# A change to a kernel

A Trainium2 kernel in Tile. Each change is traced through the code before it is run; then its result is given, and at the end why.

## The inputs

From the reference program:

~~~python
kernel_name = 'mk_recurrent_d1_jaxref_r2_9a3359'
_drawn_inputs = setup_inputs
def setup_inputs(seed: int=0):
    np.random.seed(seed)
    _w = jnp.asarray
    def _L0_attn_setup():
        import jax, jax.numpy as jnp
        import numpy as np
        D_MODEL = 512
        N_HEADS = 16
        D_K = D_MODEL // N_HEADS
        WINDOW = 256
        NEG_INF = -1e+30
        key = jax.random.key(seed)
        ks = jax.random.split(key, 9)
        d = D_MODEL
        scale = 0.02
        return {'x': jax.random.normal(ks[0], (1, 1024, d), dtype=jnp.float32), 'Wq': jax.random.normal(ks[1], (d, d), dtype=jnp.float32) * scale, 'bq': jax.random.normal(ks[2], (d,), dtype=jnp.float32) * scale, 'Wk': jax.random.normal(ks[3], (d, d), dtype=jnp.float32) * scale, 'bk': jax.random.normal(ks[4], (d,), dtype=jnp.float32) * scale, 'Wv': jax.random.normal(ks[5], (d, d), dtype=jnp.float32) * scale, 'bv': jax.random.normal(ks[6], (d,), dtype=jnp.float32) * scale, 'Wo': jax.random.normal(ks[7], (d, d), dtype=jnp.float32) * scale, 'bo': jax.random.normal(ks[8], (d,), dtype=jnp.float32) * scale}
    _L0_attn_in = _L0_attn_setup()
    def _L0_ffn_setup():
        import jax, jax.numpy as jnp
        import numpy as np
        MAX_VAL = 100.0
        key = jax.random.key(seed)
        k1, k2, k3 = jax.random.split(key, 3)
        B, S, D_IN, D_OUT = (4, 4096, 512, 512)
        x = jax.random.normal(k1, (B, S, D_IN), dtype=jnp.float32)
        weights = jax.random.normal(k2, (D_OUT, D_IN), dtype=jnp.float32)
        scale = jnp.ones((D_OUT,), dtype=jnp.float32)
        bias = jax.random.normal(k3, (D_OUT,), dtype=jnp.float32)
        return {'x': x, 'weights': weights, 'scale': scale, 'bias': bias}
    _L0_ffn_in = _L0_ffn_setup()
    _d = {'L0_attn_x': _L0_attn_in['x'], 'L0_attn_Wq': _L0_attn_in['Wq'], 'L0_attn_bq': _L0_attn_in['bq'], 'L0_attn_Wk': _L0_attn_in['Wk'], 'L0_attn_bk': _L0_attn_in['bk'], 'L0_attn_Wv': _L0_attn_in['Wv'], 'L0_attn_bv': _L0_attn_in['bv'], 'L0_attn_Wo': _L0_attn_in['Wo'], 'L0_attn_bo': _L0_attn_in['bo'], 'L0_ffn_weights': _L0_ffn_in['weights'], 'L0_ffn_scale': _L0_ffn_in['scale'], 'L0_ffn_bias': _L0_ffn_in['bias']}
    _x0 = _d['L0_attn_x']
    _d['L0_attn_x'] = jax.random.normal(jax.random.fold_in(jax.random.key(seed), 1), (8, 1024, 512), dtype=_x0.dtype)
    del _x0
    return _d
def setup_inputs(seed=0):
    import zlib
    import numpy as np
    out = dict(_drawn_inputs(seed))
    spreads = {'L0_ffn_scale': (1.0, 0.2)}
    factors = {'L0_attn_bq': 22.212, 'L0_attn_bk': 64.0, 'L0_ffn_bias': 3.253}
    for name, (base, spread) in spreads.items():
        noise = np.random.default_rng([zlib.crc32(name.encode()), seed]).standard_normal(out[name].shape)
        drawn = base * np.exp(spread * noise) if base else spread * noise
        out[name] = jnp.asarray(drawn.astype(out[name].dtype))
    for name, factor in factors.items():
        out[name] = (out[name] * factor).astype(out[name].dtype)
    return out
~~~

## The kernel

This version passes the check below.

~~~python
import math
from contextlib import ExitStack
import concourse.bass as bass
import concourse.tile as tile
from concourse import mybir
from concourse.masks import make_identity
from concourse._compat import with_exitstack
F32 = mybir.dt.float32
BF16 = mybir.dt.bfloat16
AF = mybir.ActivationFunctionType
ALU = mybir.AluOpType
AX = mybir.AxisListType
P = 128
B = 8
L = 1024
D = 512
H = 16
DK = D // H
WINDOW = 256
NT = L // P
NC = D // P
NH = P // DK
HALF = 512
EPS = 1e-5
MAX_VAL = 100.0
MASKED = -1e30
LOWEST = -3.0e38
SCALE = 1.0 / math.sqrt(DK)
NW = L // WINDOW
MT = P // NW
assert MT == 32 and DK == 32 and NW == 4
S_QUADS = [
    [(4, 0, 512)],
    [(5, 0, 512)],
    [(6, 0, 512)],
    [(7, 0, 512)],
    [(7, 512, 1024)],
    [(4, 512, 640), (6, 512, 896)],
    [(5, 512, 768), (1, 0, 256)],
    [(3, 0, 512)],
    [(0, 0, 128), (2, 0, 384)],
]
T_QUADS = [
    [(1, 0, 0)],
    [(1, 1, 0)],
    [(1, 2, 0)],
    [(1, 3, 0)],
    [(1, 4, 0)],
    [(1, 5, 128), (1, 7, 384)],
    [(1, 6, 256), (0, 2, 256)],
    [(0, 0, 0)],
    [(0, 1, 128), (0, 3, 384)],
]
NQ = len(T_QUADS)
assert NQ == len(S_QUADS)
FIRST = {1: 0, 0: 6}
LAST = {1: 6, 0: 8}
TOTAL = {1: 0, 0: 7}
@with_exitstack
def tile_gated_window_attention(
    ctx: ExitStack,
    tc: tile.TileContext,
    x: bass.AP,
    wq: bass.AP,
    bq: bass.AP,
    wk: bass.AP,
    bk: bass.AP,
    wv: bass.AP,
    bv: bass.AP,
    wo: bass.AP,
    bo: bass.AP,
    fw: bass.AP,
    fscale: bass.AP,
    fbias: bass.AP,
    out: bass.AP,
):
    nc = tc.nc
    PSUM = bass.MemoryType.PSUM
    def pool(name, bufs, **kw):
        return ctx.enter_context(tc.tile_pool(name=name, bufs=bufs, **kw))
    const = pool("const", 1)
    xpool = pool("xpool", 4)
    xres = pool("xres", 2)
    seq = pool("seq", 2)
    vpool = pool("vpool", 16)
    qk = pool("qk", 3)
    heads = pool("heads", 4)
    probs = pool("probs", 2)
    total = pool("total", 1)
    tmp = pool("tmp", 7)
    parts = pool("parts", 1)
    rows_p = pool("rows", 2)
    small = pool("small", 4)
    spill = pool("spill", 2, space=bass.MemoryType.DRAM)
    ps_q = pool("ps_q", 1, space=PSUM)
    ps_a = pool("ps_a", 2, space=PSUM)
    ps_t = pool("ps_t", 2, space=PSUM)
    def head_rows(h):
        return slice(h * DK, (h + 1) * DK)
    def bank(name, dtype=F32, n=512):
        return ps_t.tile([P, n], dtype, tag="bank", name=name)
    def temp(name):
        return tmp.tile([P, D], F32, tag="tmp", name=name)
    def tokens(a, b, it):
        return a[b].rearrange("(w m) d -> m w d", w=NW)[it * MT : (it + 1) * MT]
    xt = {}
    def load_x(b, it):
        where, tag = (vpool, "v") if (b, it // 4) == (0, 1) else (xpool, "x")
        t = where.tile([P, D], F32, tag=tag, name=f"x_{b}_{it}")
        nc.sync.dma_start(t, tokens(x, b, it))
        xt[b, it] = t
    staged = {}
    def fetch_weight(name, src, tiles, queue):
        staged[name] = [t[:, o, :] for t in tiles for o in range(t.shape[1])]
        n = D // len(tiles)
        for i, t in enumerate(tiles):
            queue.dma_start(t, src[i * n : (i + 1) * n, :].rearrange("(o p) d -> p o d", p=P))
    def chunks(where, tag, name):
        t = where.tile([P, NC, D], F32, tag=tag, name=name)
        return [t[:, 0:2, :], t[:, 2:4, :]]
    for it in range(4):
        load_x(0, it)
    fetch_weight("wk", wk, chunks(probs, "p", "wk_st"), nc.scalar)
    bq_c = const.tile([P, NC], F32, name="bq_c")
    bk_c = const.tile([P, NC], F32, name="bk_c")
    bv_c = const.tile([P, NC], F32, name="bv_c")
    with nc.allow_non_contiguous_dma(reason="three 2 KiB bias vectors, once"):
        for t, src in ((bq_c, bq), (bk_c, bk), (bv_c, bv)):
            nc.scalar.dma_start(t, src.rearrange("(c p) -> p c", p=P))
    for it in range(4, NT):
        load_x(0, it)
    fetch_weight("wq", wq, chunks(probs, "p", "wq_st"), nc.sync)
    fetch_weight("wv", wv, chunks(total, "total1", "wv_st"), nc.sync)
    fetch_weight("fw", fw, chunks(total, "total0", "fw_st"), nc.sync)
    rows = {}
    for name, src in (("fscale", fscale), ("fbias", fbias), ("bo", bo)):
        t = const.tile([P, D], F32, name=f"{name}_r")
        nc.sync.dma_start(t, src.partition_broadcast(P))
        rows[name] = t
    fetch_weight(
        "wo", wo,
        [heads.tile([P, 1, D], F32, tag="a0", name=f"wo_st_{o}") for o in range(NC)], nc.sync,
    )
    ident = const.tile([P, P], F32, name="ident")
    make_identity(nc, ident)
    identb = const.tile([P, P], BF16, name="identb")
    nc.vector.tensor_copy(identb, ident)
    neg_half = const.tile([P, 4], F32, name="neg_half")
    nc.gpsimd.memset(neg_half, -0.5)
    ones = const.tile([P, DK], F32, name="ones")
    nc.gpsimd.memset(ones, 1.0)
    neg1 = const.tile([P, P], BF16, name="neg1")
    nc.gpsimd.memset(neg1, -1.0)
    after = const.tile([P, P], BF16, name="after")
    place_of = const.tile([P, P], BF16, name="place_of")
    stage = const.tile([P, P], F32, name="stage")
    nc.gpsimd.memset(after, 0.0)
    nc.gpsimd.memset(stage, 0.0)
    for h in range(NH):
        nc.vector.tensor_copy(
            stage[h * MT : (h + 1) * MT, :].rearrange("r (m w) -> r m w", w=NW),
            ident[h * MT : (h + 1) * MT, h * MT : (h + 1) * MT].unsqueeze(2).to_broadcast([MT, MT, NW]),
        )
        own = after[h * MT : (h + 1) * MT, :].rearrange("r (m w) -> r m w", w=NW)
        nc.gpsimd.affine_select(
            out=own, in_=own, compare_op=ALU.is_ge, fill=MASKED, base=0,
            pattern=[[-1, MT], [0, NW]], channel_multiplier=1,
        )
    nc.vector.tensor_copy(place_of, stage)
    wT = {}
    copies = [0]
    def evacuate(dst, src):
        copies[0] += 1
        if copies[0] % 2:
            nc.vector.tensor_copy(dst, src)
        else:
            nc.scalar.copy(dst, src)
    def turn_weight(name):
        def turn(c):
            if c == 0:
                wT[name] = const.tile(
                    [P, NC, D], BF16 if name == "fw" else F32, name=f"{name}T"
                )
            dst = wT[name]
            ps = bank(f"{name}T_{c}")
            for o in range(NC):
                nc.tensor.transpose(
                    ps[:, o * P : (o + 1) * P], staged[name][o][:, c * P : (c + 1) * P], ident
                )
            if name == "fw":
                sg = temp(f"sign_{c}")
                nc.vector.tensor_scalar(sg, ps, 0.0, 2.0, ALU.is_ge, ALU.mult)
                nc.vector.tensor_scalar(dst[:, c, :], sg, -1.0, None, ALU.add)
            elif name == "wo":
                nc.vector.tensor_scalar(dst[:, c, :], ps, 0.5, None, ALU.mult)
            else:
                evacuate(dst[:, c, :], ps)
        return [lambda c=c: turn(c) for c in range(NC)]
    xnT = {}
    def norm_work(b, half):
        its = range(4 * half, 4 * half + 4)
        mv, rstd, shift_by, xn = {}, {}, {}, {}
        def stats(i, it):
            if i == 0:
                mv[0] = small.tile([P, 4, 2], F32, tag="mv", name=f"mv_{b}_{half}")
            st = small.tile([P, 6], F32, tag="st", name=f"st_{b}_{it}")
            nc.vector.bn_stats(st, xt[b, it])
            nc.vector.bn_aggr(mv[0][:, i, :], st)
        def scale():
            rstd[0] = small.tile([P, 4], F32, tag="rstd", name=f"rstd_{b}_{half}")
            nc.vector.tensor_scalar(rstd[0], mv[0][:, :, 1], EPS, None, ALU.add)
            nc.gpsimd.tensor_tensor(rstd[0], rstd[0], neg_half, ALU.pow)
            if b == 0:
                return
            shift_by[0] = small.tile([P, 4], F32, tag="nmr", name=f"nmr_{b}_{half}")
            nc.gpsimd.tensor_tensor(shift_by[0], mv[0][:, :, 0], rstd[0], ALU.mult)
            nc.gpsimd.tensor_scalar(shift_by[0], shift_by[0], -1.0, None, ALU.mult)
        def normalise(i, it):
            xn[it] = temp(f"xn_{b}_{it}")
            if b == 0:
                nc.vector.tensor_scalar(
                    xn[it], xt.pop((b, it)), mv[0][:, i, 0:1], rstd[0][:, i : i + 1],
                    ALU.subtract, ALU.mult,
                )
                return
            nc.scalar.activation(
                xn[it], xt.pop((b, it)), AF.Identity,
                bias=shift_by[0][:, i : i + 1], scale=rstd[0][:, i : i + 1],
            )
        def turn(i, it):
            if (b, half) not in xnT:
                xnT[b, half] = seq.tile([P, NC, HALF], F32, tag="xnT", name=f"xnT_{b}_{half}")
            ps = bank(f"xnT_ps_{b}_{it}")
            x = xn.pop(it)
            for c in range(NC):
                nc.tensor.transpose(ps[:, c * P : (c + 1) * P], x[:, c * P : (c + 1) * P], ident)
            nc.scalar.copy(
                xnT[b, half][:, :, i * P : (i + 1) * P], ps.rearrange("p (c t) -> p c t", c=NC)
            )
        return (
            [lambda i=i, it=it: stats(i, it) for i, it in enumerate(its)],
            scale,
            [lambda i=i, it=it: normalise(i, it) for i, it in enumerate(its)],
            [lambda i=i, it=it: turn(i, it) for i, it in enumerate(its)],
        )
    def xn_cols(b, it):
        return xnT[b, it // 4][:, :, (it % 4) * P : (it % 4 + 1) * P]
    vt, qt, kt, gd = {}, {}, {}, {}
    def product(name, pairs, cost, after):
        hold = []
        def chunk(i, n, pair):
            if i == 0:
                hold.append(bank(name))
            lhsT, rhs = pair()
            for q in range(NH):
                cols = head_rows(q)
                nc.tensor.matmul(
                    hold[0][cols, :], lhsT=lhsT[:, cols], rhs=rhs,
                    start=(i == 0), stop=(i == n - 1), skip_group_check=True,
                )
            if i == n - 1:
                after(hold[0])
        n = len(pairs)
        return [(cost, lambda i=i, pair=pair: chunk(i, n, pair)) for i, pair in enumerate(pairs)]
    def values_work(b, it):
        def after(ps):
            vt[b, it] = vpool.tile([P, D], F32, tag="v", name=f"v_{b}_{it}")
            nc.scalar.copy(vt[b, it], ps)
        return product(
            f"v_ps_{b}_{it}",
            [(lambda c=c: (xn_cols(b, it)[:, c, :], wT["wv"][:, c, :])) for c in range(NC)],
            0.86,
            after,
        )
    def heads_work(b, g, half, which):
        w, bias, into = {"q": ("wq", bq_c, qt), "k": ("wk", bk_c, kt)}[which]
        def after(ps):
            if (b, g) not in into:
                into[b, g] = qk.tile([P, L], F32, tag=which, name=f"{which}_{b}_{g}")
            nc.scalar.activation(
                into[b, g][:, half * HALF : (half + 1) * HALF], ps, AF.Identity,
                bias=bias[:, g : g + 1], scale=1.0,
            )
        return product(
            f"{which}_ps_{b}_{g}_{half}",
            [
                (lambda c=c: (wT[w][:, c, g * P : (g + 1) * P], xnT[b, half][:, c, :]))
                for c in range(NC)
            ],
            0.86,
            after,
        )
    def gate_work(b, it):
        part, y, t = {}, {}, {}
        def split(k):
            if k == 0:
                for i in range(3):
                    part[i] = parts.tile([P, NC, P], BF16, tag=f"x{i}", name=f"x{i}_{b}_{it}", bufs=2)
                part["rest"] = temp(f"rest_{b}_{it}").rearrange("p (c t) -> p c t", c=NC)
            src = xn_cols(b, it) if k == 0 else part["rest"]
            nc.scalar.copy(part[k], src)
            nc.gpsimd.tensor_tensor(
                part["rest"] if k == 0 else part[2], src, part[k], ALU.subtract
            )
        def after(ps):
            y[0] = temp(f"y_{b}_{it}")
            nc.vector.tensor_tensor(y[0], ps, rows["fscale"], ALU.mult)
            nc.gpsimd.tensor_tensor(y[0], y[0], rows["fbias"], ALU.add)
            nc.gpsimd.tensor_scalar(y[0], y[0], MAX_VAL, -MAX_VAL, ALU.min, ALU.max)
        def squash():
            t[0] = temp(f"t_{b}_{it}")
            nc.scalar.activation(t[0], y[0], AF.Tanh, scale=0.5)
        def finish():
            nc.vector.scalar_tensor_tensor(t[0], t[0], 1.0, y[0], ALU.add, ALU.mult)
            if b not in gd:
                gd[b] = spill.tile([NT, P, D], F32, tag="g", name=f"g_{b}")
            nc.sync.dma_start(gd[b][it], t[0])
        main = product(
            f"y_ps_{b}_{it}",
            [(lambda i=i, c=c: (part[i][:, c, :], wT["fw"][:, c, :])) for i in range(3) for c in range(NC)],
            0.22,
            after,
        )
        return lambda: split(0), lambda: split(1), main, squash, finish
    mt = const.tile([P, NT, P], BF16, name="mt")
    nc.gpsimd.memset(mt, 0.0)
    pm = const.tile([P, 2, NT, NH], F32, name="pm")
    nc.gpsimd.memset(pm, LOWEST)
    shift = {}
    def quad(name):
        return ps_q.tile([P, NH, 512], F32, tag="quad", name=name)
    def maxima_quad(b, g, n):
        sc = quad(f"s_{b}_{g}_{n}")
        at = 0
        for i, lo, hi in S_QUADS[n]:
            own = lo <= i * P < hi
            w = hi - lo
            for h in range(NH):
                nc.tensor.matmul(
                    sc[:, h, at : at + w],
                    lhsT=qt[b, g][head_rows(h), i * P : (i + 1) * P],
                    rhs=kt[b, g][head_rows(h), lo:hi],
                    start=(at == 0),
                    stop=not own,
                    skip_group_check=True,
                )
            if own:
                for h in range(NH):
                    nc.tensor.matmul(
                        sc[:, h, at + w - P : at + w],
                        lhsT=place_of[head_rows(h), :],
                        rhs=after[head_rows(h), :],
                        start=False,
                        stop=True,
                        skip_group_check=True,
                    )
            at += w
        at = 0
        for i, lo, hi in S_QUADS[n]:
            w = hi - lo
            nc.vector.tensor_reduce(
                pm[:, 0 if lo == 0 else 1, i, :], sc[:, :, at : at + w], AX.X, ALU.max
            )
            at += w
    def shift_parts(half):
        its = slice(half * 4, half * 4 + 4)
        m = small.tile([P, 4, NH], F32, tag="m", name="m")
        nc.vector.tensor_tensor(m, pm[:, 0, its, :], pm[:, 1, its, :], ALU.max)
        piece = mt.rearrange("p i (h r) -> p i h r", h=NH)[:, its]
        nc.vector.tensor_copy(piece[:, :, :, 0], m)
        nc.vector.tensor_tensor(m, m, piece[:, :, :, 0], ALU.subtract)
        nc.vector.tensor_copy(piece[:, :, :, 1], m)
        nc.vector.tensor_tensor(piece[:, :, :, 2], m, piece[:, :, :, 1], ALU.subtract)
    def shift_rows(b, g, half):
        ps = bank(f"mT_ps_{b}_{g}_{half}", BF16)
        for i in range(4):
            nc.tensor.transpose(ps[:, i * P : (i + 1) * P], mt[:, half * 4 + i, :], identb)
        t = rows_p.tile([P, HALF], BF16, tag=f"shift{half}", name=f"shift_{b}_{g}_{half}")
        nc.scalar.copy(t, ps)
        shift[b, g, half] = t
    def segments(n):
        at, segs = 0, []
        for f, j, lo in T_QUADS[n]:
            segs.append((f, j, lo, HALF - lo, at))
            at += HALF - lo
        return segs, at
    pts = {}
    def probs_quad(b, g, n):
        segs, width = segments(n)
        sc = quad(f"t_{b}_{g}_{n}")
        for k, (f, j, lo, w, at) in enumerate(segs):
            q0 = f * HALF + lo
            for h in range(NH):
                nc.tensor.matmul(
                    sc[:, h, at : at + w],
                    lhsT=kt[b, g][head_rows(h), j * P : (j + 1) * P],
                    rhs=qt[b, g][head_rows(h), q0 : q0 + w],
                    start=(k == 0),
                    stop=False,
                    skip_group_check=True,
                )
        for f, j, lo, w, at in segs:
            if j * P >= f * HALF:
                for h in range(NH):
                    nc.tensor.matmul(
                        sc[:, h, at : at + P],
                        lhsT=after[head_rows(h), :],
                        rhs=place_of[head_rows(h), :],
                        start=False,
                        stop=False,
                        skip_group_check=True,
                    )
        for f, j, lo, w, at in segs:
            for h in range(NH):
                r = slice(h * DK, h * DK + 3)
                nc.tensor.matmul(
                    sc[:, h, at : at + w],
                    lhsT=neg1[r, :],
                    rhs=shift[b, g, f][r, lo : lo + w],
                    start=False,
                    stop=True,
                    skip_group_check=True,
                )
        into = [f for f in (0, 1) if TOTAL[f] == n]
        if into:
            pt = total.tile([P, NH, HALF], F32, tag=f"total{into[0]}", name=f"p_{b}_{g}_{n}")
        else:
            pt = probs.tile([P, NH, HALF], F32, tag="p", name=f"p_{b}_{g}_{n}")
        nc.scalar.activation(pt[:, :, :width], sc[:, :, :width], AF.Exp, scale=SCALE)
        pts[b, g, n] = pt
    av = {}
    aT = {}
    def attend_quad(b, g, n):
        segs, _ = segments(n)
        for k, (f, j, lo, w, at) in enumerate(segs):
            first = n == FIRST[f]
            if first:
                av[b, g, f] = ps_a.tile([P, HALF], F32, tag="av", name=f"av_{b}_{g}_{f}")
            for h in range(NH):
                nc.tensor.matmul(
                    av[b, g, f][head_rows(h), lo : lo + w],
                    lhsT=vt[b, j][:, g * P + h * DK : g * P + (h + 1) * DK],
                    rhs=pts[b, g, n][:, h, at : at + w],
                    start=first,
                    stop=(n == LAST[f] and all(s[0] != f for s in segs[k + 1 :])),
                    skip_group_check=True,
                )
    def add_probs(b, g, n):
        def add(f, m, lo, w, at):
            t, p = pts[b, g, TOTAL[f]], pts[b, g, m]
            n_at_once = max(HALF // w, 1)
            for h in range(0, NH, n_at_once):
                hs = slice(h, h + n_at_once)
                nc.gpsimd.tensor_tensor(
                    t[:, hs, lo : lo + w], t[:, hs, lo : lo + w], p[:, hs, at : at + w], ALU.add
                )
        for f, j, lo, w, at in segments(n)[0]:
            if n > TOTAL[f]:
                add(f, n, lo, w, at)
        for f in (0, 1):
            if n == TOTAL[f]:
                for early in range(FIRST[f], n):
                    for f2, j, lo, w, at in segments(early)[0]:
                        if f2 == f:
                            add(f, early, lo, w, at)
    inv = {}
    def sum_keys(b, g, f):
        ps = bank(f"sum_{b}_{g}_{f}")
        for h in range(NH):
            nc.tensor.matmul(
                ps[head_rows(h), :],
                lhsT=ones,
                rhs=pts[b, g, TOTAL[f]][:, h, :],
                start=True,
                stop=True,
                skip_group_check=True,
            )
        inv[b, g, f] = temp(f"r_{b}_{g}_{f}")
        nc.scalar.copy(inv[b, g, f], ps)
    def invert(b, g, f, part):
        r = inv[b, g, f][:, part * P : (part + 1) * P]
        nc.vector.reciprocal(r, r)
    def normalise_heads(b, g, f, part=None):
        if part is None or part == 0:
            where, tag = (heads, f"a{f}") if b + 1 < B else (vpool, "v")
            aT[b, g, f] = where.tile([P, HALF], F32, tag=tag, name=f"aT_{b}_{g}_{f}")
        cols = slice(0, HALF) if part is None else slice(part * P, (part + 1) * P)
        nc.vector.tensor_tensor(
            aT[b, g, f][:, cols], av[b, g, f][:, cols], inv[b, g, f][:, cols], ALU.mult
        )
    back = {}
    def output_work(b, it):
        def fetch():
            g = xres.tile([P, D], F32, tag="gb", name=f"gb_{b}_{it}")
            nc.sync.dma_start(g, gd[b][it])
            xr = xres.tile([P, D], F32, tag="xb", name=f"xb_{b}_{it}")
            nc.sync.dma_start(xr, tokens(x, b, it))
            back[it] = g, xr
        def after(ps):
            gb, xr = back.pop(it)
            s = temp(f"s_{b}_{it}")
            nc.vector.tensor_tensor(s, ps, rows["bo"], ALU.add)
            nc.gpsimd.tensor_tensor(s, s, gb, ALU.mult)
            nc.gpsimd.tensor_tensor(s, s, xr, ALU.add)
            nc.sync.dma_start(tokens(out, b, it), s)
        main = product(
            f"o_ps_{b}_{it}",
            [
                (lambda g=g: (aT[b, g, it // 4][:, (it % 4) * P : (it % 4 + 1) * P], wT["wo"][:, g, :]))
                for g in range(NC)
            ],
            0.86,
            after,
        )
        return fetch, main
    def row_work():
        wide = []
        def spread():
            wide.append(temp("bvb").rearrange("p (c t) -> p c t", c=NC))
            nc.vector.tensor_copy(wide[0], bv_c.unsqueeze(2).to_broadcast([P, NC, P]))
        def after(ps):
            nc.vector.scalar_tensor_tensor(rows["bo"], rows["bo"], 0.5, ps, ALU.mult, ALU.add)
        return [(0, spread)] + product(
            "bo_ps", [(lambda c=c: (wide[0][:, c, :], wT["wo"][:, c, :])) for c in range(NC)], 0.86, after
        )
    class Block:
        def __init__(self, at, main):
            self.at, self.main, self.head, self.tail = at, main, [], []
        def work(self):
            return [(0, fn) for fn in self.head] + self.main + self.tail
    blocks = []
    def plan(b, g):
        at, more = (b, g), b + 1 < B
        def near(i, by):
            return blocks[min(max(i + by, 0), len(blocks) - 1)]
        def qk(bb, gg, half, *between):
            for i, which in enumerate("qk"):
                blocks.append(Block(at, heads_work(bb, gg, half, which)))
                if between:
                    between[i]()
        def v(it):
            blocks.append(Block(at, values_work(b + 1, it)))
        def o(it):
            fetch, main = output_work(b - 1, it)
            blocks.append(Block(at, main))
            blocks[-2].head.append(fetch)
        def gate(bb, it):
            pre0, pre1, main, squash, finish = gate_work(bb, it)
            blocks.append(Block(at, main))
            i = len(blocks) - 1
            if i < 4:
                near(i, -4).head.append(pre0)
            else:
                near(i, -4).tail.append((0, pre0))
            near(i, -1).head.append(pre1)
            later.append((i + 2, squash))
            later.append((i + 4, finish))
        def norm(half, i):
            stats, scale, normalise, turn = norm_work(b + 1, half)
            for k in range(4):
                near(i, -5 + k // 2).head.append(stats[k])
            near(i, -3).head.append(scale)
            for k in range(4):
                near(i, k // 2).head.append(normalise[k])
            for k in range(3):
                block = near(i, k + 1)
                block.main.insert(len(block.main) // 2, (0.5, turn[k]))
            near(i, 3).tail.append((0.5, turn[3]))
        n0 = len(blocks)
        if not more:
            if g < 2:
                qk(b, g + 2, 0)
                qk(b, g + 2, 1)
                for it in ((4, 5, 6, 7), (0, 1, 2, 3))[g]:
                    o(it)
            else:
                for k in range(12):
                    if k % 3 == 2:
                        gate(b, (g - 2) * 4 + k // 3)
                    else:
                        blocks.append(Block(at, [(0.3, lambda: None)]))
        elif g == 0:
            for half in range(2):
                if b == 0:
                    qk(b, 2, half, lambda: gate(0, 2 * half), lambda: gate(0, 2 * half + 1))
                    for fn in turn_weight("wo")[2 * half : 2 * half + 2]:
                        blocks.append(Block(at, [(0.5, fn)]))
                else:
                    qk(b, 2, half)
                    for it in range(4):
                        o((1 - half) * 4 + it)
            if b == 0:
                blocks.append(Block(at, row_work()))
            for it in range(4):
                blocks[n0 + 1 + it].head.append(lambda it=it: load_x(b + 1, it))
        elif g == 1:
            qk(b, 3, 0)
            gate(b, 4)
            qk(b, 3, 1, lambda: gate(b, 5), lambda: gate(b, 6))
            norm(0, n0 + 2)
            v(0)
            gate(b, 7)
            v(1)
            for it in range(4, NT):
                blocks[n0 + 3].tail.append((0, lambda it=it: load_x(b + 1, it)))
        elif g == 2:
            v(2)
            qk(b + 1, 0, 0)
            v(3)
            qk(b + 1, 0, 1)
            v(4)
            v(5)
            norm(1, n0)
        else:
            for half in range(2):
                if b + 2 < B:
                    qk(b + 1, 1, half, lambda: None, lambda: gate(b + 1, 2 * half))
                    v(6 + half)
                    gate(b + 1, 2 * half + 1)
                else:
                    qk(b + 1, 1, half)
                    v(6 + half)
    later = []
    for b in range(B):
        for g in range(NC):
            plan(b, g)
    for i, fn in later:
        if i < len(blocks):
            blocks[i].head.append(fn)
        else:
            blocks[-1].tail.append((0, fn))
    def beside(b, g):
        return [atom for block in blocks if block.at == (b, g) for atom in block.work()]
    class Beside:
        def __init__(self, work):
            self.work = list(work)
            self.cost = sum(c for c, _ in self.work)
            self.spent = 0.0
        def fill(self, share):
            while self.work and self.spent + self.work[0][0] / 2 <= share * self.cost + 1e-9:
                c, fn = self.work.pop(0)
                self.spent += c
                fn()
        def finish(self):
            self.fill(2.0)
    ctx.enter_context(tc.manual_schedule())
    norms = [norm_work(0, half) for half in range(2)]
    for stats, scale, normalise, turn in norms:
        for fn in stats + [scale]:
            fn()
        if stats is norms[0][0]:
            for k in range(4):
                normalise[k]()
                turn[k]()
            for fn in turn_weight("wk"):
                fn()
    for _, fn in heads_work(0, 0, 0, "k"):
        fn()
    for k in range(4):
        norms[1][2][k]()
        norms[1][3][k]()
    for fn in turn_weight("wq"):
        fn()
    for _, fn in heads_work(0, 0, 1, "q"):
        fn()
    start = heads_work(0, 0, 1, "k") + heads_work(0, 0, 0, "q")
    start += [(0.5, fn) for fn in turn_weight("wv")]
    for it in range(NT):
        start += values_work(0, it)
        if it == 3:
            start += [(0.5, fn) for fn in turn_weight("fw")]
    for half in range(2):
        start += heads_work(0, 1, half, "q") + heads_work(0, 1, half, "k")
    start = Beside(start)
    for n in range(NQ):
        maxima_quad(0, 0, n)
        if n == 6:
            shift_parts(1)
        if n == NQ - 1:
            shift_parts(0)
        start.fill((n + 1) / NQ)
        if n == 7:
            shift_rows(0, 0, 1)
    start.finish()
    steps = [(b, g, n) for b in range(B) for g in range(NC) for n in range(NQ)]
    side = None
    for s, (b, g, n) in enumerate(steps):
        nxt = (b, g + 1) if g + 1 < NC else (b + 1, 0)
        if nxt[0] == B:
            nxt = None
        old = None if (b, g) == (0, 0) else (b, g - 1) if g else (b - 1, NC - 1)
        if n == 0:
            side = Beside(beside(b, g))
        probs_quad(b, g, n)
        if s:
            attend_quad(*steps[s - 1])
            add_probs(*steps[s - 1])
        if n in (0, 2) and old is not None:
            end = (*old, 1 if n == 0 else 0)
            invert(*end, 2)
            invert(*end, 3)
            normalise_heads(*end)
        side.fill((n + 0.27) / NQ)
        if n == 0:
            shift_rows(b, g, 0)
        if n == 7 and nxt is not None:
            shift_rows(*nxt, 1)
        if n == LAST[1] + 2:
            sum_keys(b, g, 1)
        if n == 1 and old is not None:
            sum_keys(*old, 0)
        if nxt is not None:
            maxima_quad(*nxt, n)
            if n == 6:
                shift_parts(1)
            if n == 8:
                shift_parts(0)
        if n == LAST[1] + 2:
            invert(b, g, 1, 0)
            invert(b, g, 1, 1)
        if n == 1 and old is not None:
            invert(*old, 0, 0)
            invert(*old, 0, 1)
        if n == NQ - 1:
            side.finish()
        else:
            side.fill((n + 1) / NQ)
    b, g = B - 1, NC - 1
    attend_quad(b, g, NQ - 1)
    add_probs(b, g, NQ - 1)
    for part in (2, 3):
        invert(b, g, 1, part)
    normalise_heads(b, g, 1)
    units = {it: output_work(b, it) for it in range(NT)}
    order = (4, 5, 6, 7, 0, 1, 2, 3)
    units[4][0]()
    for i, it in enumerate(order):
        if it == 6:
            sum_keys(b, g, 0)
        if i + 1 < NT:
            units[order[i + 1]][0]()
        if it < 4:
            invert(b, g, 0, it)
            normalise_heads(b, g, 0, it)
        for _, fn in units[it][1]:
            fn()
_INS = [
    "L0_attn_x",
    "L0_attn_Wq",
    "L0_attn_bq",
    "L0_attn_Wk",
    "L0_attn_bk",
    "L0_attn_Wv",
    "L0_attn_bv",
    "L0_attn_Wo",
    "L0_attn_bo",
    "L0_ffn_weights",
    "L0_ffn_scale",
    "L0_ffn_bias",
]
_OUTS = [((B, L, D), "float32")]
def kernel(**inputs):
    import numpy as _np
    import concourse.bacc as _bacc
    import concourse.tile as _tile
    from concourse import mybir as _mybir
    from concourse.bass_utils import run_bass_kernel_spmd as _run
    nc = _bacc.Bacc("TRN2", target_bir_lowering=False, num_devices=1)
    arrays, args = {}, []
    for name in _INS:
        a = _np.ascontiguousarray(inputs[name])
        arrays[f"in_{name}_dram"] = a
        args.append(
            nc.dram_tensor(
                f"in_{name}_dram", a.shape, _mybir.dt.from_np(a.dtype), kind="ExternalInput"
            ).ap()
        )
    for i, (shape, dtype) in enumerate(_OUTS):
        dt = _mybir.dt.from_np(_np.dtype(dtype))
        args.append(nc.dram_tensor(f"out_{i}_dram", shape, dt, kind="ExternalOutput").ap())
    with _tile.TileContext(nc) as tc:
        tile_gated_window_attention(tc, *args)
    r = _run(nc, [arrays], core_ids=[0])
    got = tuple(r.results[0][f"out_{i}_dram"] for i in range(len(_OUTS)))
    return got[0]
~~~

## The check

Each version is built for the chip and then run in the instruction-level simulator with its race detector on. The run must end, and the outputs must be finite and agree with the reference within bounds. A version can fail by a data race, a semaphore race, a deadlock, NaN or inf, wrong values, a read of memory that it has not written, or a refusal by the build. The simulator fills memory that was never written with NaN and refuses most reads of bytes that still belong to an earlier tile. Tile gives a tile its slot at its first write; tiles of one tag take their slots in the order in which the code first writes them, while other ready work may be reordered; a deadlock over slots is found when the kernel is built.

## Change 1, to the kernel above

~~~diff
--- before.py
+++ after.py
@@ -82,9 +82,9 @@
     xpool = pool("xpool", 4)
     xres = pool("xres", 2)
     seq = pool("seq", 2)
-    vpool = pool("vpool", 16)
+    vpool = pool("vpool", 12)
     qk = pool("qk", 3)
-    heads = pool("heads", 4)
+    heads = pool("heads", 6)
     probs = pool("probs", 2)
     total = pool("total", 1)
     tmp = pool("tmp", 7)
@@ -167,6 +167,9 @@
             pattern=[[-1, MT], [0, NW]], channel_multiplier=1,
         )
     nc.vector.tensor_copy(place_of, stage)
+    class Work:
+        def __init__(self, cost, run, halves=None, edge=False):
+            self.cost, self.run, self.halves, self.edge = cost, run, halves, edge
     wT = {}
     copies = [0]
     def evacuate(dst, src):
@@ -248,20 +251,24 @@
     vt, qt, kt, gd = {}, {}, {}, {}
     def product(name, pairs, cost, after):
         hold = []
-        def chunk(i, n, pair):
-            if i == 0:
+        n = len(pairs)
+        def chunk(i, part=None):
+            if i == 0 and part != 1:
                 hold.append(bank(name))
-            lhsT, rhs = pair()
+            lhsT, rhs = pairs[i]()
+            at = slice(0, 512) if part is None else slice(part * 256, part * 256 + 256)
             for q in range(NH):
                 cols = head_rows(q)
                 nc.tensor.matmul(
-                    hold[0][cols, :], lhsT=lhsT[:, cols], rhs=rhs,
-                    start=(i == 0), stop=(i == n - 1), skip_group_check=True,
-                )
-            if i == n - 1:
+                    hold[0][cols, at], lhsT=lhsT[:, cols], rhs=rhs[:, at],
+                    start=(i == 0 and part != 1), stop=(i == n - 1), skip_group_check=True,
+                )
+            if i == n - 1 and part != 0:
                 after(hold[0])
-        n = len(pairs)
-        return [(cost, lambda i=i, pair=pair: chunk(i, n, pair)) for i, pair in enumerate(pairs)]
+        def work(i):
+            halves = [Work(cost / 2, lambda p=p: chunk(i, p)) for p in range(2)]
+            return Work(cost, lambda: chunk(i), halves if cost > 0.5 else None)
+        return [work(i) for i in range(n)]
     def values_work(b, it):
         def after(ps):
             vt[b, it] = vpool.tile([P, D], F32, tag="v", name=f"v_{b}_{it}")
@@ -290,7 +297,12 @@
             0.86,
             after,
         )
-    def gate_work(b, it):
+    signs = []
+    def wide_signs():
+        for c in range(NC):
+            signs.append(xpool.tile([P, D], F32, tag="x", name=f"signs_{c}"))
+            nc.gpsimd.tensor_copy(signs[c], wT["fw"][:, c, :])
+    def gate_work(b, it, plain=False):
         part, y, t = {}, {}, {}
         def split(k):
             if k == 0:
@@ -321,6 +333,14 @@
             0.22,
             after,
         )
+        if plain:
+            main = product(
+                f"y_ps_{b}_{it}",
+                [(lambda c=c: (xn_cols(b, it)[:, c, :], signs[c])) for c in range(NC)],
+                0.86,
+                after,
+            )
+            return None, None, main, squash, finish
         return lambda: split(0), lambda: split(1), main, squash, finish
     mt = const.tile([P, NT, P], BF16, name="mt")
     nc.gpsimd.memset(mt, 0.0)
@@ -482,8 +502,7 @@
         nc.vector.reciprocal(r, r)
     def normalise_heads(b, g, f, part=None):
         if part is None or part == 0:
-            where, tag = (heads, f"a{f}") if b + 1 < B else (vpool, "v")
-            aT[b, g, f] = where.tile([P, HALF], F32, tag=tag, name=f"aT_{b}_{g}_{f}")
+            aT[b, g, f] = heads.tile([P, HALF], F32, tag=f"a{f}", name=f"aT_{b}_{g}_{f}")
         cols = slice(0, HALF) if part is None else slice(part * P, (part + 1) * P)
         nc.vector.tensor_tensor(
             aT[b, g, f][:, cols], av[b, g, f][:, cols], inv[b, g, f][:, cols], ALU.mult
@@ -520,129 +539,118 @@
             nc.vector.tensor_copy(wide[0], bv_c.unsqueeze(2).to_broadcast([P, NC, P]))
         def after(ps):
             nc.vector.scalar_tensor_tensor(rows["bo"], rows["bo"], 0.5, ps, ALU.mult, ALU.add)
-        return [(0, spread)] + product(
+        return [Work(0, spread)] + product(
             "bo_ps", [(lambda c=c: (wide[0][:, c, :], wT["wo"][:, c, :])) for c in range(NC)], 0.86, after
         )
+    STEADY = (
+        "V4 G2 V5 q20 V7 G3 V6 k20 q21 G4 k21",
+        "q30 G5 k30 N0 O4 G6 q31 O5 G7 k31 O6",
+        "N1 k00' O7 V0' O0 O1 q01' O2 k01' O3",
+        "q00' V1' q11' G0' V2' k10' G1' V3' k11' q10'",
+    )
+    OPENING = (
+        "V4 G0 V5 q20 V7 G1 V6 k20 q21 k21",
+        "q30 G2 k30 G3 N0 W0 W1 G4 q31 W2 k31 G5 W3",
+        "k00' G6 N1 R G7 V0' V1' q00' q01' k01'",
+        "q11' G0' V2' k10' G1' V3' k11' q10'",
+    )
+    CLOSING = (
+        "V4 V5 q20 V7 V6 k20 q21 k21",
+        "q30 O4 k30 O5 q31 O6 k31 O7",
+        "O0 H2 O1 H3 O2 H4 O3 H5",
+        "H6 H7",
+    )
     class Block:
         def __init__(self, at, main):
             self.at, self.main, self.head, self.tail = at, main, [], []
         def work(self):
-            return [(0, fn) for fn in self.head] + self.main + self.tail
-    blocks = []
-    def plan(b, g):
-        at, more = (b, g), b + 1 < B
-        def near(i, by):
-            return blocks[min(max(i + by, 0), len(blocks) - 1)]
-        def qk(bb, gg, half, *between):
-            for i, which in enumerate("qk"):
-                blocks.append(Block(at, heads_work(bb, gg, half, which)))
-                if between:
-                    between[i]()
-        def v(it):
-            blocks.append(Block(at, values_work(b + 1, it)))
-        def o(it):
-            fetch, main = output_work(b - 1, it)
-            blocks.append(Block(at, main))
-            blocks[-2].head.append(fetch)
-        def gate(bb, it):
-            pre0, pre1, main, squash, finish = gate_work(bb, it)
-            blocks.append(Block(at, main))
-            i = len(blocks) - 1
-            if i < 4:
-                near(i, -4).head.append(pre0)
+            return [Work(0, fn) for fn in self.head] + self.main + [Work(0, fn) for fn in self.tail]
+    blocks, links = [], []
+    def link(i, fn, tail=False):
+        links.append((i, fn, tail))
+    def plan(b, g, text):
+        for word in text.split():
+            kind, number = word[0], word.strip("'")[1:]
+            bb = b + word.count("'")
+            i = len(blocks)
+            if kind == "N":
+                half = int(number)
+                stats, scale, normalise, turn = norm_work(b + 1, half)
+                for k in range(4):
+                    link(i - 3 + k // 2, stats[k])
+                    link(i + 1 + k // 2, normalise[k])
+                    link(i + 2 + k // 2, Work(0.5, turn[k], edge=True))
+                link(i - 1, scale)
+                continue
+            if kind in "qk":
+                main = heads_work(bb, int(number[0]), int(number[1]), kind)
+            elif kind == "V":
+                main = values_work(bb, int(number))
+            elif kind == "W":
+                main = [Work(0.5, turn_weight("wo")[int(number)])]
+            elif kind == "R":
+                main = row_work()
+            elif kind == "O":
+                fetch, main = output_work(b - 1, int(number))
+                link(i - 1, fetch)
             else:
-                near(i, -4).tail.append((0, pre0))
-            near(i, -1).head.append(pre1)
-            later.append((i + 2, squash))
-            later.append((i + 4, finish))
-        def norm(half, i):
-            stats, scale, normalise, turn = norm_work(b + 1, half)
-            for k in range(4):
-                near(i, -5 + k // 2).head.append(stats[k])
-            near(i, -3).head.append(scale)
-            for k in range(4):
-                near(i, k // 2).head.append(normalise[k])
-            for k in range(3):
-                block = near(i, k + 1)
-                block.main.insert(len(block.main) // 2, (0.5, turn[k]))
-            near(i, 3).tail.append((0.5, turn[3]))
-        n0 = len(blocks)
-        if not more:
-            if g < 2:
-                qk(b, g + 2, 0)
-                qk(b, g + 2, 1)
-                for it in ((4, 5, 6, 7), (0, 1, 2, 3))[g]:
-                    o(it)
-            else:
-                for k in range(12):
-                    if k % 3 == 2:
-                        gate(b, (g - 2) * 4 + k // 3)
-                    else:
-                        blocks.append(Block(at, [(0.3, lambda: None)]))
-        elif g == 0:
-            for half in range(2):
-                if b == 0:
-                    qk(b, 2, half, lambda: gate(0, 2 * half), lambda: gate(0, 2 * half + 1))
-                    for fn in turn_weight("wo")[2 * half : 2 * half + 2]:
-                        blocks.append(Block(at, [(0.5, fn)]))
-                else:
-                    qk(b, 2, half)
-                    for it in range(4):
-                        o((1 - half) * 4 + it)
-            if b == 0:
-                blocks.append(Block(at, row_work()))
-            for it in range(4):
-                blocks[n0 + 1 + it].head.append(lambda it=it: load_x(b + 1, it))
-        elif g == 1:
-            qk(b, 3, 0)
-            gate(b, 4)
-            qk(b, 3, 1, lambda: gate(b, 5), lambda: gate(b, 6))
-            norm(0, n0 + 2)
-            v(0)
-            gate(b, 7)
-            v(1)
-            for it in range(4, NT):
-                blocks[n0 + 3].tail.append((0, lambda it=it: load_x(b + 1, it)))
-        elif g == 2:
-            v(2)
-            qk(b + 1, 0, 0)
-            v(3)
-            qk(b + 1, 0, 1)
-            v(4)
-            v(5)
-            norm(1, n0)
-        else:
-            for half in range(2):
-                if b + 2 < B:
-                    qk(b + 1, 1, half, lambda: None, lambda: gate(b + 1, 2 * half))
-                    v(6 + half)
-                    gate(b + 1, 2 * half + 1)
-                else:
-                    qk(b + 1, 1, half)
-                    v(6 + half)
-    later = []
+                pre0, pre1, main, squash, finish = gate_work(bb, int(number), kind == "H")
+                if pre0 is not None:
+                    link(i - 4, pre0, i >= 4)
+                    link(i - 1, pre1)
+                link(i + 2, squash)
+                link(i + 4, finish)
+            blocks.append(Block((b, g), main))
     for b in range(B):
         for g in range(NC):
-            plan(b, g)
-    for i, fn in later:
-        if i < len(blocks):
-            blocks[i].head.append(fn)
+            n0 = len(blocks)
+            plan(b, g, (OPENING if b == 0 else STEADY if b + 1 < B else CLOSING)[g])
+            if b + 1 == B:
+                if g == 0:
+                    link(n0 + 2, wide_signs)
+            elif g == 0:
+                for it in range(4):
+                    link(n0 + 1 + it, lambda b=b, it=it: load_x(b + 1, it))
+            elif g == 1:
+                for it in range(4, NT):
+                    link(n0 + (6 if b == 0 else 5), lambda b=b, it=it: load_x(b + 1, it), True)
+    for i, fn, tail in links:
+        block = blocks[min(max(i, 0), len(blocks) - 1)]
+        if isinstance(fn, Work):
+            block.main.insert(len(block.main) // 2, fn)
+        elif tail or i >= len(blocks):
+            block.tail.append(fn)
         else:
-            blocks[-1].tail.append((0, fn))
+            block.head.append(fn)
     def beside(b, g):
-        return [atom for block in blocks if block.at == (b, g) for atom in block.work()]
+        return [work for block in blocks if block.at == (b, g) for work in block.work()]
     class Beside:
-        def __init__(self, work):
+        def __init__(self, work, own):
             self.work = list(work)
-            self.cost = sum(c for c, _ in self.work)
-            self.spent = 0.0
-        def fill(self, share):
-            while self.work and self.spent + self.work[0][0] / 2 <= share * self.cost + 1e-9:
-                c, fn = self.work.pop(0)
-                self.spent += c
-                fn()
+            self.own = list(own)
+        def share(self):
+            even = (sum(w.cost for w in self.work) + sum(self.own)) / len(self.own)
+            return even - self.own.pop(0)
+        def fill(self, want):
+            spent, edge = 0.0, []
+            while self.work:
+                w = self.work[0]
+                if w.edge:
+                    edge.append(w)
+                elif spent + w.cost / 2 <= want + 1e-9:
+                    w.run()
+                elif w.halves and spent + w.cost / 4 <= want:
+                    self.work[0:1] = w.halves
+                    continue
+                else:
+                    break
+                spent += w.cost
+                self.work.pop(0)
+            for w in edge:
+                w.run()
+            return spent
         def finish(self):
-            self.fill(2.0)
+            self.fill(1e9)
     ctx.enter_context(tc.manual_schedule())
     norms = [norm_work(0, half) for half in range(2)]
     for stats, scale, normalise, turn in norms:
@@ -654,43 +662,46 @@
                 turn[k]()
             for fn in turn_weight("wk"):
                 fn()
-    for _, fn in heads_work(0, 0, 0, "k"):
-        fn()
+    for w in heads_work(0, 0, 0, "k"):
+        w.run()
     for k in range(4):
         norms[1][2][k]()
         norms[1][3][k]()
     for fn in turn_weight("wq"):
         fn()
-    for _, fn in heads_work(0, 0, 1, "q"):
-        fn()
+    for w in heads_work(0, 0, 1, "q"):
+        w.run()
     start = heads_work(0, 0, 1, "k") + heads_work(0, 0, 0, "q")
-    start += [(0.5, fn) for fn in turn_weight("wv")]
-    for it in range(NT):
+    start += heads_work(0, 1, 1, "q") + heads_work(0, 1, 0, "k")
+    start += [Work(0.5, fn) for fn in turn_weight("wv")]
+    start += heads_work(0, 1, 1, "k") + heads_work(0, 1, 0, "q")
+    for it in range(4):
         start += values_work(0, it)
-        if it == 3:
-            start += [(0.5, fn) for fn in turn_weight("fw")]
-    for half in range(2):
-        start += heads_work(0, 1, half, "q") + heads_work(0, 1, half, "k")
-    start = Beside(start)
+    start += [Work(0.5, fn) for fn in turn_weight("fw")]
+    start = Beside(start, [0] * NQ)
     for n in range(NQ):
         maxima_quad(0, 0, n)
         if n == 6:
             shift_parts(1)
         if n == NQ - 1:
             shift_parts(0)
-        start.fill((n + 1) / NQ)
+        start.fill(start.share())
         if n == 7:
             shift_rows(0, 0, 1)
     start.finish()
     steps = [(b, g, n) for b in range(B) for g in range(NC) for n in range(NQ)]
     side = None
     for s, (b, g, n) in enumerate(steps):
-        nxt = (b, g + 1) if g + 1 < NC else (b + 1, 0)
-        if nxt[0] == B:
-            nxt = None
+        last = (b, g) == (B - 1, NC - 1)
+        nxt = None if last else (b, g + 1) if g + 1 < NC else (b + 1, 0)
         old = None if (b, g) == (0, 0) else (b, g - 1) if g else (b - 1, NC - 1)
+        turn = {0: (b, g, 0), 7: (*nxt, 1) if nxt else None}.get(n)
+        add = {LAST[1] + 2: (b, g, 1), 1: (*old, 0) if old else None}.get(n)
         if n == 0:
-            side = Beside(beside(b, g))
+            own = [0.6, 0.86 * (old is not None), 0, 0, 0, 0, 0, 0.6 * (not last), 0.86]
+            side = Beside(beside(b, g), own)
+        mine = side.own[0]
+        share = side.share()
         probs_quad(b, g, n)
         if s:
             attend_quad(*steps[s - 1])
@@ -700,37 +711,29 @@
             invert(*end, 2)
             invert(*end, 3)
             normalise_heads(*end)
-        side.fill((n + 0.27) / NQ)
-        if n == 0:
-            shift_rows(b, g, 0)
-        if n == 7 and nxt is not None:
-            shift_rows(*nxt, 1)
-        if n == LAST[1] + 2:
-            sum_keys(b, g, 1)
-        if n == 1 and old is not None:
-            sum_keys(*old, 0)
+        share -= side.fill(min(max(1.15 - mine, 0.0), share) if nxt else share)
+        if turn:
+            shift_rows(*turn)
+        if add:
+            sum_keys(*add)
         if nxt is not None:
             maxima_quad(*nxt, n)
             if n == 6:
                 shift_parts(1)
             if n == 8:
                 shift_parts(0)
-        if n == LAST[1] + 2:
-            invert(b, g, 1, 0)
-            invert(b, g, 1, 1)
-        if n == 1 and old is not None:
-            invert(*old, 0, 0)
-            invert(*old, 0, 1)
+        if add:
+            for part in range(4 if last and n == 8 else 2):
+                invert(*add, part)
+            if last and n == 8:
+                normalise_heads(*add)
         if n == NQ - 1:
             side.finish()
         else:
-            side.fill((n + 1) / NQ)
+            side.fill(share)
     b, g = B - 1, NC - 1
     attend_quad(b, g, NQ - 1)
     add_probs(b, g, NQ - 1)
-    for part in (2, 3):
-        invert(b, g, 1, part)
-    normalise_heads(b, g, 1)
     units = {it: output_work(b, it) for it in range(NT)}
     order = (4, 5, 6, 7, 0, 1, 2, 3)
     units[4][0]()
@@ -742,8 +745,8 @@
         if it < 4:
             invert(b, g, 0, it)
             normalise_heads(b, g, 0, it)
-        for _, fn in units[it][1]:
-            fn()
+        for w in units[it][1]:
+            w.run()
 _INS = [
     "L0_attn_x",
     "L0_attn_Wq",
~~~

### Trace

1. Hunks in order.
   - Pools: `vpool` 16→12, `heads` 4→6.
   - New class `Work`.
   - `product` may split a chunk into two 256-column halves of one `bank` tile.
   - `wide_signs` and a `plain` gate: fp32 signs in `xpool` tag "x".
   - `normalise_heads` always uses `heads`.
   - Planner replaced by `STEADY`/`OPENING`/`CLOSING` texts; `Beside` budgets per step and defers `edge` work.
   - Prologue leaves V4..V7 of batch 0 to group 0.
   - Main loop moves fills, sums and inversions; the last `normalise_heads(b, g, 1)` moves into step 8.

2. Space. `vpool` loses four 2 KiB tiles per partition. `heads` has tags a0 and a1, so it gains four. Net SBUF change is zero. PSUM stays at 4+2+2 banks.

3. Halves. Does part 1 of chunk 0, with `start=(i == 0 and part != 1)` false, add onto stale data? Part 0 runs first with start on each of the four quadrants. The Trainium skill's PSUM page says such a matmul clears the written-bits of the whole 2 KiB bank on the quadrants it writes. Columns 256..511 therefore have clear bits and part 1 overwrites them. Later chunks find both halves set and add. `after` runs only for `part != 0` on the last chunk, and halves are adjacent in `work`. The sums are right.

4. `vpool` with 12 slots. First writes: x_0_4..7 (4), v_0_0..3 (8), then V4 V5 V7 V6 (12). V0' in group 2 reuses an x slot, already normalised. In steady state 8 tiles of b plus V0'..V3' make 12. V4 of b+1 needs a v_b slot. The last read of v_b is `attend_quad(b,3,8)`, called in step (b+1,0,0) before `side.fill`. The reader is already in the code, so no cycle forms.

5. Are v_4..7 ready in the same group? Tile j=4 is in T_QUADS[4], attended at step 5; j=5 and 7 at step 6; j=6 at step 7. OPENING group 0 costs 8×3.44+2×2.64=32.8, plus own 2.06, or 3.87 a step. V4 ends at 3.44, V7 at 16.4, V6 at 22.5. About 18.7 is spent after step 4, 22.6 after step 5 and 26.5 after step 6. STEADY spends more per step. CLOSING spends 3.4: V7 ends at 13.8 against 18.9, V6 at 17.2 against 22. Each is written before its first read.

6. q and k, three slots each. q(b,2) is written in group 0 beside q(b,0) and q(b,1). q30 comes in group 1, after `probs_quad(b,0,8)` has read q(b,0). q01', k00', k01' come in group 2; `maxima_quad(b+1,0,·)` in group 3 uses only q half 1 until n=6, and q00' is the first block there. In OPENING q00' already sits in group 2. The prologue's q half 0 and k half 1 come first in `start`, at 4.27 a step, before n=4. Order holds.

7. xnT, two slots. N0 in STEADY has O4 as block i; turns go to i+2 and i+3. The last readers of half 0 are k30 (before) and the splits of G2, G3 (group 0). N1's slot last served k31 and the first split of G7, both in group 1. OPENING's first split of G7 is in the tail four blocks ahead, before N1's turns.

8. `edge` work runs after the rest of its fill. Can a consumer run first? N1's last turns sit mid-O0, and q01' starts after 1.72+3.44 more work; a fill is about 2.9. In OPENING q00', which needs only half 0, separates V1' from q01'. N0's consumers are in the next group. The deferral never overtakes a reader.

9. Two turns may run while a product holds one of the two banks. The second turn takes the first's slot after its `nc.scalar.copy`, which needs nothing from the open product. Slots come from a free pool, so the open bank is not demanded.

10. `tmp`, seven slots: does deferral overfill it? The tightest place is OPENING G4 (block 16): xn×4, y and t of G3, then y of G4 and rest of G5 at the block's end, which is 8 if turns 0,1 are still pending. Group 1 costs about 28.3+2.9 over 9, or 3.47 a step; about 12.4 is spent by the end of step 3. The turns sit near 14.5. Step 4's second fill starts near 13.6 and ends near 15.9, before the block ends at 16.85, so the turns have run and 6 remain. N1 there peaks at xn×4, y and t of G6, y of G7: 7, with no r tile, freed at step 2. STEADY block 16: xn×4, y of G6, rest of G7 is 6, then t of G6 makes 7. It fits with nothing spare.

11. `heads`, six per tag. Four wo_st tiles are read last by W3 in group 1; aT[0,0,0] is the fifth. Later, four aT of b−1 plus two of b make six; the seventh comes at (b,3,·), after O0..O3 and O7 finish in group 2. It closes.

12. Gates. `parts` has 2 bufs; OPENING G2(11), G3(13), G4(16) start splits at tails 7, 9, 12, so two are live. In `spill`, gd[b+1] is first written in group 3, after the reads of gd[b−1] end in group 2. `xres` holds at most two fetched pairs.

13. `wide_signs` runs in the head of block 2 of batch 7. x_7_* were consumed in batch 6, so four slots are free. `nc.gpsimd.tensor_copy` goes SBUF to SBUF. H2 comes in group 2, so `signs[c]` exists. Both matmul operands are fp32. Late squashes and finishes land in the last tail in link order, before the final outputs fetch gd.

14. Final group: at n=8 `sum_keys` reads total1, complete after `add_probs` of n=6 at step 7; av for f=1 ended then too. All four parts of r are inverted before `normalise_heads`. For f=0 the closing loop inverts parts 0..3 one by one. `nxt` of None is guarded in `turn` and the fill.

15. Weighing. No printed line gives a wrong order or an unwritten read. The riskiest new access is the slot reuse in `vpool`, closed by `attend_quad(*steps[s - 1])` preceding `side.fill`. Next is the full `tmp` pool, whose count rests on fill arithmetic; a miss could be a deadlock at build. The forecast is a pass.

Verdict before the run: it passes the check (chance of passing: 79 in 100).

### Result

The version passed the check. It also gave the right result on a Trainium2 chip.

## Why change 1 passed

A near version deadlocked:

~~~text
DeadlockException: Deadlock detected!
Tile x0_0_7_2121 (needed by I-2125, InstTensorCopy from kernel.py::313) is waiting for a slot of tag 'x0' of pool 'parts' (bufs=2); all of that tag's slots are held by x0_0_5_2025, x0_0_6_2100.
Tile s_0_2_8_2188 (needed by I-2189, InstMatmult from kernel.py::359) is waiting for a slot of tag 'quad' of pool 'ps_q' (bufs=1); all of that tag's slots are held by t_0_1_8_2144.
If the tiles on a line above must be live at the same time, raise bufs= for their tag or give some of them another tag.
  line 784, in kernel: with _tile.TileContext(nc) as tc:
~~~

From that version to this one:

~~~diff
--- before.py
+++ after.py
@@ -551,6 +551,6 @@
     OPENING = (
         "V4 G0 V5 q20 V7 G1 V6 k20 q21 k21",
-        "q30 G2 k30 G3 N0 W0 W1 q31 G4 W2 k31 W3 G5",
-        "k00' N1 G6 G7 R V0' V1' q01' k01' q00'",
+        "q30 G2 k30 G3 N0 W0 W1 G4 q31 W2 k31 G5 W3",
+        "k00' G6 N1 R G7 V0' V1' q00' q01' k01'",
         "q11' G0' V2' k10' G1' V3' k11' q10'",
     )
~~~

The place closest to breaking is the gate's `parts` tiles: `tag=f"x{i}"` with `bufs=2`. A gate's x0 takes its slot at its first write in `split(0)`, which `link(i - 4, pre0, i >= 4)` puts in the tail four blocks ahead, and the slot is released only when the gate's own block's matmuls have read it. Its x1 and x2 are first written by `split(1)`, in the head of block i - 1. So, with each engine's order fixed by `manual_schedule`, a gate's first split should follow the main of the gate two before it: written earlier, it holds up ScalarE, and the build deadlocks if that main is behind work that waits for ScalarE.

The passing OPENING keeps this. With blocks counted from 0, G4 is 16, G5 20, G6 23 and G7 25. The first splits of G5, G6 and G7 fall in the tails of 16, 19 and 21. G7's x0 is therefore asked for after G5's main at 20, and at most two x0 tiles are live.

In the near version G5 is last in group 1, at 21, with G6 at 23 and G7 at 24. G7's split falls in the tail of block 20, before G5's main. The message shows this: x0_0_7 waits while x0_0_5 and x0_0_6 hold both slots. The second line, s_0_2_8 behind t_0_1_8 on the one `quad` slot, closes the cycle: the Exp that reads t_0_1_8 is behind the stalled ScalarE copy, and the rest of G5's matmuls is behind s_0_2_8 on TensorE.

The deciding rule is in the code: the bufs count, the four-block lead, the text order and the engine order that `manual_schedule` fixes. The message confirms it.

The trace in hindsight. The forecast was right, but step 12, which should have closed the real risk, stops short. It counts "G2(11), G3(13), G4(16)" and concludes "two are live"; G5 to G7, where the near version died, are never counted. Recounted, their splits fall at tails 16, 19 and 21 against mains at 20, 23 and 25, so the conclusion holds.

Step 7: "the splits of G2, G3 (group 0)" is false for G2. In STEADY its first split is in the tail of V3', in the previous batch's group 3; this is earlier and harmless.

Step 10: "the block ends at 16.85" should be 16.80 (13.16 + 2.64 + 1.0).

The pass settles the `tmp` and `vpool` doubts for the build. The chip gave the right result.

To carry over. When a change reorders work that takes pool slots several blocks ahead of its use, number every block and check, for each such tile, that the use releasing the slot it needs comes before its early first write; cover every gate, also across group boundaries.
